# A change to a kernel

A Trainium2 kernel in Tile. Each change is traced through the code before it is run; then its result is given, and at the end why.

## The inputs

The reference program's inputs, by name, type and shape:

~~~text
x: float32 [4, 32, 128, 128]
L0_conv_norm1_w: float32 [1]
L0_conv_norm1_b: float32 [1]
L0_conv_Kcw: float32 [1, 32, 32, 17, 2]
L0_conv_Ksw: float32 [32, 1]
L0_conv_Qcw: float32 [1, 32, 32, 17, 2]
L0_conv_Qsw: float32 [32, 1]
L0_conv_Vcw: float32 [1, 32, 32, 17, 2]
L0_conv_Vsw: float32 [32, 1]
L0_conv_Pcw: float32 [32, 1, 64, 33, 2]
L0_conv_Psw: float32 [1, 32]
L0_conv_attn_w: float32 [1]
L0_conv_attn_b: float32 [1]
L0_conv_norm2_w: float32 [1]
L0_conv_norm2_b: float32 [1]
L0_conv_m0cw: float32 [1, 1, 64, 33, 2]
L0_conv_m0sw: float32 [1, 1]
L0_conv_m1cw: float32 [1, 1, 64, 33, 2]
L0_conv_m1sw: float32 [1, 1]
L0_conv_mon_w: float32 [1]
L0_conv_mon_b: float32 [1]
L1_attn_W1: float32 [256, 16]
L1_attn_b1: float32 [16]
L1_attn_w2: float32 [16, 1]
L1_attn_b2: float32 [1]
L1_ffn_router_w: float32 [128, 8]
L1_ffn_router_b: float32 [8]
L1_ffn_expert_w: float32 [8, 128, 128]
L1_ffn_expert_b: float32 [8, 128]
~~~

## The kernel

This version passes the check below. Parts that the changes do not touch are left out, as marked.

~~~python
import numpy as np
import concourse.bass as bass
import concourse.tile as tile
from concourse import mybir
from concourse.masks import make_identity
F32 = mybir.dt.float32
AF = mybir.ActivationFunctionType
ALU = mybir.AluOpType
AX = mybir.AxisListType
PSUM = bass.MemoryType.PSUM
P = 128
B, T, H, C = 4, 32, 128, 128
NH = 32
KX, KY = 64, 33
KA = 17
GI = 8
NPIX = H * C
A = 16
# ... lines 19 to 26 stand in the diff
B1, W2, RB = 11, 27, 43
NSMALL = 51
def _constants():
    w = np.arange(P)
    kx = np.concatenate([np.arange(32), np.arange(-32, 0)])
    ky = np.arange(KY)
    th = 2 * np.pi / P
    c, s = np.cos(th * np.outer(w, kx)), np.sin(th * np.outer(w, kx))
    rows = np.concatenate([c, -s, -c], 1)
    inv_rows = np.concatenate([c.T, -s.T], 0)
    angle = th * np.outer(w, ky)
    cc, cs = np.cos(angle), np.sin(angle)
    cols1 = np.concatenate([cc[:, 32:33], cs, cc, -cs], 1) / NPIX
    cols2 = np.concatenate([0 * cc[:, :1], -cc, cs, cc], 1) / NPIX
    twice = np.where(ky == 0, 1.0, 2.0)[:, None]
    re, im = twice * cc.T, -twice * cs.T
    inv_cols = np.concatenate([re, im], 0)
    p = np.arange(P)
    same = (p[:, None] % 32 == np.arange(32)[None, :]).astype(np.float64)
    block = (p[:, None] // 32 == np.arange(4)[None, :]).astype(np.float64)
    eye = np.eye(32)
    comb = np.zeros((4, 32, 3, 32))
    comb[0, :, 0], comb[3, :, 0] = eye, -eye
    comb[1, :, 1], comb[2, :, 1] = eye, eye
    comb[:, :, 2] = -comb[:, :, 0]
    halves = np.concatenate([np.eye(64), np.eye(64)], 0)
    group = (p[:, None] // 4 == p[None, :] // 4) / (4.0 * NPIX / C * T)
    of_group = p[:, None] // 4 == np.arange(32)[None, :]
    by_p = np.concatenate(
        [rows, inv_rows, cols1, cols2, same, block, comb.reshape(P, 96), halves, group, of_group / 4],
        1,
    )
    return by_p.astype(np.float32), inv_cols.astype(np.float32)
NX = 1 + 3 * KY
NCONST = 192 + 128 + 2 * NX + 32 + 4 + 96 + 64 + P + 32
NM = KX * KY
NK = 13
def _signs():
    groups = []
    a = 0
    for m in GROUP_SIZES:
        s = np.zeros((A + 1, 2**m), np.float32)
        for n in range(2**m):
            for i in range(m):
                s[a + i, n] = -1.0 if n >> i & 1 else 1.0
        groups.append(s)
        a += m
    groups[0][A] = 1.0
    return np.concatenate(groups, 1)
def _inv_std(nc, small, out, var, eps, nhalf):
    n = out.shape[1]
    ve = small.tile([P, n], F32, name="ve", tag=f"ve{n}")
    nc.vector.tensor_scalar(ve, var, eps, None, ALU.add)
    nc.gpsimd.tensor_tensor(out, ve, nhalf.to_broadcast([P, n]), ALU.pow)
def layer0(
    tc, x, kcw, qcw, vcw, pcw, m0cw, m1cw, mcol0, heads, small_row, by_p, inv_cols, dram, x1
):
    nc = tc.nc
    pools = [tc.tile_pool(name="l0_const", bufs=1), tc.tile_pool(name="l0_ps", bufs=2, space=PSUM)]
    pools.append(tc.tile_pool(name="l0_x", bufs=2))
    const, ps, images = (p.__enter__() for p in pools)
    def load(b):
        xt = images.tile([P, T, C], F32, name=f"x_{b}", tag="x")
        for g in range(0, T, GI):
            eng = nc.sync if g % 16 == 0 else nc.scalar
            eng.dma_start(out=xt[:, g : g + GI], in_=x[b, g : g + GI].rearrange("t w c -> w t c"))
        return xt
    loaded = load(0)
    cst = const.tile([P, NCONST], F32, name="cst")
    nc.sync.dma_start(out=cst, in_=by_p)
    icol = const.tile([2 * KY, P], F32, name="icol")
    nc.sync.dma_start(out=icol, in_=inv_cols)
    at = [0]
# ... lines 100 to 105 left out
    same, block = columns(32), columns(4)
    comb, halves, group, of_group = columns(96), columns(64), columns(P), columns(32)
    par = const.tile([P, NSMALL], F32, name="par")
    nc.sync.dma_start(out=par, in_=small_row.partition_broadcast(P))
    ident = const.tile([P, P], F32, name="ident")
    make_identity(nc, ident)
    mean_w = const.tile([P, P], F32, name="mean_w")
    nc.vector.memset(mean_w, 0.5 / P)
    ones = const.tile([P, P], F32, name="ones")
    nc.vector.memset(ones, 1.0)
    mcw, energy, cross = [], [], []
    for n, src in enumerate((m0cw, m1cw)):
        t = const.tile([P, KY, 2], F32, name=f"mcw{n}_raw")
        m = const.tile([P, 2], F32, name=f"mcol{n}")
        for half in range(2):
            rows_h = slice(half * KX, (half + 1) * KX)
            nc.scalar.dma_start(out=t[rows_h], in_=src)
            nc.scalar.dma_start(out=m[rows_h], in_=mcol0[n])
        w = const.tile([P, 2, KY], F32, name=f"mcw{n}")
        nc.vector.tensor_copy(w, t.rearrange("p y r -> p r y"))
        mcw.append(w)
        sq = const.tile([P, 2, KY], F32, name=f"msq{n}")
        nc.vector.tensor_mul(sq, w, w)
        en = const.tile([P, KY], F32, name=f"energy{n}")
        nc.vector.tensor_tensor(en, sq[:, 0], sq[:, 1], ALU.add)
        lone = const.tile([P, 1], F32, name=f"lone{n}")
        nc.vector.tensor_scalar(lone, en[:, 0:1], 0.5, None, ALU.mult)
        nc.vector.tensor_scalar(en, en, 2.0, None, ALU.mult)
        h = const.tile([P, 2], F32, name=f"hermitian{n}")
# ... lines 135 to 137 left out
        cr = const.tile([P, KY], F32, name=f"cross{n}")
# ... lines 139 to 146 left out
        energy.append(en)
        cross.append(cr)
    w_re = const.tile([P, KA, NH], F32, name="w_re")
    w_im = const.tile([P, KA, NH], F32, name="w_im")
    qk = const.tile([NH, NH], F32, name="qk")
    gb = const.tile([P, 2, 2, NM], F32, name="gb")
    hs = const.tile([NH, 4], F32, name="hs")
    nc.scalar.dma_start(out=hs, in_=heads)
    ks, qs, vs, psw = (hs[:, i : i + 1] for i in range(4))
    pv = const.tile([2 * NH, 1], F32, name="pv")
    nc.scalar.dma_start(out=pv[:NH], in_=heads[:, 2:3])
    nc.scalar.dma_start(out=pv[NH:], in_=heads[:, 2:3])
    psw2 = const.tile([2 * NH, 1], F32, name="psw2")
# ... lines 160 to 162 left out
    with tc.tile_pool(name="l0_prep", bufs=1) as prep:
        def padded(src, name):
            raw = prep.tile([NH, 32, KA, 2], F32, name=f"{name}_raw")
            nc.sync.dma_start(out=raw, in_=src)
            out = []
            for ri in range(2):
                t = prep.tile([NH, KX, KA], F32, name=f"{name}_{ri}")
# ... lines 170 to 179 left out
                out.append(t)
# ... lines 181 to 184 left out
        nc.vector.tensor_scalar(k_re, k_re, ks, None, ALU.add)
# ... lines 186 to 189 left out
        for part, (a, b, c, d, op) in enumerate(
# ... lines 191 to 194 left out
        ):
# ... lines 196 to 202 left out
            dst = (w_re, w_im)[part]
            for y0 in range(0, KA, 16):
                n = min(16, KA - y0)
                pt = ps.tile([P, 16, NH], F32, name="pt", tag="a")
                for y in range(n):
                    nc.tensor.transpose(
                        pt[:, y, :],
                        wd[:, y0 + y].rearrange("n h x -> n (h x)"),
                        ident[:NH, :NH],
                    )
                nc.vector.tensor_copy(dst[:, y0 : y0 + n], pt[:, :n])
        nc.vector.memset(w_re[96:97, 0], 0.0)
        qk1 = prep.tile([NH, 1], F32, name="qk1")
        nc.vector.tensor_scalar(qk1, qs, ks, 128.0, ALU.mult, ALU.mult)
        qkd = prep.tile([NH, NH], F32, name="qkd")
        nc.vector.tensor_scalar(qkd, ident[:NH, :NH], qk1, None, ALU.mult)
        ones_n = prep.tile([NH, NH], F32, name="ones_n")
        nc.vector.memset(ones_n, 1.0)
        pq = ps.tile([NH, NH], F32, name="pq", tag="a")
        nc.tensor.matmul(pq, ones_n, qkd, start=True, stop=True)
        nc.vector.tensor_copy(qk, pq)
        pw = prep.tile([NH, KX, KY, 2], F32, name="pw")
        nc.sync.dma_start(out=pw, in_=pcw)
        p1 = prep.tile([NH, KX, KA], F32, name="p1")
        nc.vector.tensor_scalar(p1, pw[:, :, :KA, 0], psw, None, ALU.add)
# ... lines 228 to 230 left out
        ):
            g = prep.tile([NH, KX, KY], F32, name=f"g{ri}")
            nc.vector.tensor_scalar(g, pw[:, :, :, ri], vs, None, ALU.mult)
            nc.vector.tensor_mul(t1, p1, b)
            nc.vector.tensor_mul(t2, pw[:, :, :KA, 1], d)
# ... lines 236 to 244 left out
    work = [
        tc.tile_pool(name="l0_big", bufs=1),
        tc.tile_pool(name="l0_grp", bufs=2),
        tc.tile_pool(name="l0_small", bufs=1),
    ]
    big, grp, small = (p.__enter__() for p in work)
    pools += work
# ... lines 252 to 258 left out
    def per_image(name):
        return small.tile([P, T], F32, name=name, tag=name)
    def scalars(op, name, a, b):
        out = per_image(name)
        if isinstance(b, float) or b.shape[1] == 1:
# ... lines 264 to 267 left out
    def inv_std(name, var, n=T):
        ve, r, t = (one(f"{name}{k}", n) for k in ("_ve", "", "_t"))
        nc.vector.tensor_scalar(ve, var, 1e-5, None, ALU.add)
        nc.scalar.activation(r, ve, AF.Ln)
        nc.scalar.activation(r, r, AF.Exp, scale=-0.5)
# ... lines 273 to 277 left out
    def stats(name, st):
        pk = small.tile([P, 2, T], F32, name="pk", tag="pk")
        sq = small.tile([P, T, 2], F32, name="pk_sq", tag="pk_sq")
        nc.vector.tensor_tensor(pk[:, 0], st[:, :, 1], st[:, :, 4], ALU.add)
        nc.vector.tensor_tensor(pk[:, 1], st[:, :, 2], st[:, :, 5], ALU.add)
        nc.vector.tensor_mul(sq, st[:, :, 1::3], st[:, :, 1::3])
        nc.vector.scalar_tensor_tensor(
            pk[:, 1], pk[:, 1], 1.0 / 64, sq[:, :, 0], ALU.mult, ALU.add
        )
        nc.vector.tensor_tensor(pk[:, 1], pk[:, 1], sq[:, :, 1], ALU.add)
        m = ps.tile([P, 2, T], F32, name="m", tag="wide")
        nc.tensor.matmul(m, mean_w, pk, start=True, stop=True)
        mean, var = per_image(f"{name}_mean"), per_image(f"{name}_var")
        nc.vector.tensor_copy(mean, m[:, 0])
        nc.vector.tensor_mul(var, mean, mean)
        nc.vector.tensor_tensor(var, m[:, 1], var, ALU.subtract)
        return mean, var
    def forward(images, c1, c2, take, change=None):
        n = c1.shape[1]
        z = grp.tile([P, GI, 192], F32, name="z", tag="z")
        for k in range(0, GI, 2):
            pz = ps.tile([P, 2, 192], F32, name="pz", tag="a")
            for j in range(2):
                nc.tensor.matmul(pz[:, j], images[k + j], rows, start=True, stop=True)
            evacuate(z[:, k : k + 2], pz)
        if change is not None:
            change(z)
        for k in range(0, GI, 4):
            px = ps.tile([P, 4, n], F32, name="px", tag="b")
# ... lines 307 to 310 left out
    def inverse(spec, take):
        for k in range(0, GI, 4):
            pv2 = ps.tile([2 * KY, 4, P], F32, name="pv2", tag="a")
            for j in range(4):
                nc.tensor.matmul(pv2[:, j], spec[:, k + j], inv, start=True, stop=True)
            v = grp.tile([2 * KY, 4, P], F32, name="v", tag="v", bufs=3)
            evacuate(v, pv2)
            four = ps.tile([P, 4, C], F32, name="four", tag="b")
# ... lines 319 to 325 left out
    def sums(name, matrix, src):
        m = ps.tile(list(src.shape), F32, name=name, tag="wide")
        nc.tensor.matmul(m, matrix, src, start=True, stop=True)
        return m
    def one(name, n=1):
        return small.tile([P, n], F32, name=name, tag=name)
    def image_sums(b, xt):
        s12 = ps.tile([P, 2, T], F32, name="s12", tag="wide")
        for g in GROUPS:
            xx2 = grp.tile([P, GI, C], F32, name="xx2", tag="pr", bufs=6)
            nc.scalar.activation(xx2, xt[:, g : g + GI], AF.Square)
            for t in range(GI):
                for k, src in enumerate((xt[:, g + t], xx2[:, t])):
                    nc.tensor.matmul(
                        s12[:, k, g + t : g + t + 1], src, ones[:, 0:1], start=True, stop=True
                    )
        sv = small.tile([P, 2, T], F32, name="sv", tag="sv")
# ... lines 343 to 345 left out
        mg = sums("mg", group, tot)
# ... lines 347 to 351 left out
        gr, _ = inv_std("gn_r", gv, 1)
        gs = one("gs")
        nc.vector.tensor_mul(gs, gm, gr)
        both = small.tile([P, 2, 32], F32, name="both", tag="both")
        nc.vector.tensor_scalar(both[:, 0], of_group, gr, None, ALU.mult)
        nc.vector.tensor_scalar(both[:, 1], of_group, gs, -1.0, ALU.mult, ALU.mult)
        by_group = small.tile([P, 2, 32], F32, name="by_group", tag="by_group")
        nc.vector.tensor_copy(by_group, sums("bg", ones, both))
        n = 1 + 2 * KY
        colg = small.tile([P, 2, n], F32, name="colg", tag="colg")
# ... lines 362 to 373 left out
        y12 = small.tile([P, 2, T], F32, name="y12", tag="y12")
# ... lines 375 to 380 left out
        my = sums("my", ones, y12)
# ... lines 382 to 385 left out
        yr, _ = inv_std("n1_r", yv)
# ... lines 387 to 389 left out
    for b in range(B):
        xt = loaded
        by_group, colg, m128, ysc = normed
        if b + 1 < B:
# ... lines 394 to 396 left out
        for g in GROUPS:
            def scaled(k, px):
                i = slice(g + k, g + k + 4)
# ... lines 400 to 405 left out
            forward([xt[:, g + t] for t in range(GI)], colg[:, 0], colg[:, 1], scaled, less_mean)
# ... lines 407 to 417 left out
        for part in range(2):
            nc.sync.dma_start(
                out=xd[:, part].rearrange("t x y -> x t y"),
                in_=xx[64 * part : 64 * part + 64, :, 1 + KY :],
            )
        xm = big.tile([P, 2 * KA, T], F32, name=f"xm_{b}", tag="rs")
        xp = ps.tile([P, KA, T], F32, name="xp", tag="wide")
# ... lines 425 to 431 left out
        so = ps.tile([T, T], F32, name="so", tag="wide")
# ... lines 433 to 437 left out
        sod = grp.tile([T, T, T], F32, name="sod", tag="pr", bufs=6)
        nc.vector.tensor_tensor(
            sod,
            ident[:T, :T].unsqueeze(2).to_broadcast([T, T, T]),
# ... lines 442 to 444 left out
        sp = ps.tile([P, T, 16], F32, name="sp", tag="b")
        for yy in range(KA):
            xs_p = xp[:, yy].unsqueeze(2).to_broadcast(tt)
            xs_s = xm[:, yy].unsqueeze(2).to_broadcast(tt)
            pa = grp.tile(tt, F32, name="pa", tag="pr", bufs=6)
            pb = grp.tile(tt, F32, name="pb", tag="pr", bufs=6)
            for k, t in enumerate((pa, pb)):
# ... lines 452 to 456 left out
            for j, (wt, pp, h) in enumerate(
                (w, p, h) for w, p in ((w_re, pa), (w_im, pb)) for h in range(2)
            ):
                nc.tensor.matmul(
                    sp[32 * j : 32 * j + 32],
                    wt[:, yy],
# ... lines 463 to 466 left out
        spt = grp.tile([P, T, 16], F32, name="spt", tag="v", bufs=3)
        nc.scalar.copy(spt, sp)
        nn = [2 * NH, T, 16]
        sc = ps.tile(nn, F32, name="sc", tag="wide")
# ... lines 471 to 485 left out
        ph = grp.tile(nn, F32, name="ph", tag="pr", bufs=6)
        mx = small.tile([2 * NH, 16], F32, name="mx", tag="mx")
        nc.vector.tensor_reduce(mx, sc.rearrange("n s t -> n t s"), AX.X, ALU.max)
        nc.vector.tensor_tensor(ph, sc, mx.unsqueeze(1).to_broadcast(nn), ALU.subtract)
        nc.scalar.activation(ph, ph, AF.Exp)
        sm = small.tile([2 * NH, 16], F32, name="sm", tag="mx")
# ... lines 492 to 510 left out
        for h in range(2):
            r = slice(32 * h, 32 * h + 32)
            cm = ps.tile([P, T, 16], F32, name="cm", tag="a")
            nc.tensor.matmul(cm, pv[r].to_broadcast([NH, P]), ph[r], start=True, stop=True)
            cd = grp.tile([P, T, 16], F32, name="cd", tag="v", bufs=3)
# ... lines 516 to 520 left out
        bd = small.tile([P, 4, T], F32, name="bd", tag="bd")
# ... lines 522 to 527 left out
        q = big.tile([P, T, C], F32, name=f"q_{b}", tag="q")
        def skips(c0):
            px = ps.tile([P, 4, P], F32, name="pxt", tag="a")
            for k in range(4):
                for j in range(4):
                    nc.tensor.matmul(
                        px[32 * j : 32 * j + 32, k],
                        xt[:, :, c0 + 4 * k + j],
                        ident,
# ... lines 537 to 539 left out
            xq = grp.tile([P, 4, P], F32, name="xq", tag="v", bufs=3)
            for k in range(4):
                g = c0 // 4 + k
                nc.scalar.activation(
# ... lines 544 to 547 left out
                    scale=by_group[:, 0, g : g + 1],
                )
            sk = ps.tile([P, 16, T], F32, name="sk", tag="b")
# ... lines 551 to 557 left out
        for x0 in range(0, KX, NK):
            nk = min(NK, KX - x0)
            m = nk * KY
            po = ps.tile([P, NK * KY], F32, name="po", tag="a")[:, :m]
            for i in range(4):
                xb = grp.tile([P, 2, NK * KY], F32, name="xb", tag="xb", bufs=4)[:, :, :m]
# ... lines 564 to 571 left out
                xw = ps.tile([P, 2, 512], F32, name="xw", tag="wide")[:, :, :m]
                for r in range(2):
                    nc.scalar.copy(xw[:, r], xb[:, r])
                for k in range(2):
                    for ri in range(2):
                        u = grp.tile([P, 2, NK * KY], F32, name="u", tag="pr", bufs=6)[:, :, :m]
# ... lines 578 to 582 left out
                        for r in range(2):
                            j = 2 * ri + r
                            nc.tensor.matmul(
                                po[32 * j : 32 * j + 32],
# ... lines 587 to 591 left out
                if i % 2 and at_c < C:
                    skips(at_c)
                    at_c += 16
            nc.scalar.copy(rs[:, x0 : x0 + nk].rearrange("p x y -> p (x y)"), po)
        yf = big.tile([P, T, 2, KY], F32, name=f"yf_{b}", tag="spec")
        for y0 in range(0, KY, 8):
            n = min(8, KY - y0)
            py = ps.tile([P, 8, 2, T], F32, name="py", tag="b")
            for k in range(n):
                for part in range(2):
                    nc.tensor.matmul(
                        py[64 * part : 64 * part + 64, k],
                        rs[:, :, y0 + k],
                        comb[:, 32 * part : 32 * part + 64],
# ... lines 606 to 609 left out
        st = grp.tile([P, T, 6], F32, name="st", tag="st")
        for g in GROUPS:
            def add_p(k, four):
                i = slice(g + k, g + k + 4)
                nc.vector.tensor_tensor(q[:, i], q[:, i], four, ALU.add)
                for t in range(g + k, g + k + 4):
                    nc.vector.bn_stats(st[:, t], q[:, t])
            inverse(yf[:, g : g + GI].rearrange("p t r y -> p t (r y)"), add_p)
        qm, qv = stats("q", st)
        qr, _ = inv_std("q_r", qv)
# ... lines 620 to 622 left out
        r2, _ = inv_std("r2", va)
        nc.vector.tensor_mul(r2, r2, ra)
        nc.vector.tensor_scalar(r2, r2, par[:, N2W : N2W + 1], None, ALU.mult)
        xr = xt
# ... lines 627 to 631 left out
        def spectra(layer, src):
# ... lines 633 to 640 left out
            for g in GROUPS:
                def weighted(k, px):
                    i = slice(g + k, g + k + 4)
                    part = grp.tile([P, 4, 2 * KY], F32, name="part", tag="part", bufs=3)
# ... lines 645 to 648 left out
                    nc.vector.tensor_tensor(
                        halves(part), halves(px[:, :, : 2 * KY]), over_modes(1), ALU.mult
                    )
                    nc.gpsimd.tensor_tensor(spec[:, i], spec[:, i], part, ALU.add)
                forward([src[:, g + t] for t in range(GI)], cols1[:, 1:], cols2[:, 1:], weighted)
            nc.vector.memset(spec[0:1, :, 0], 0.0)
            return spec, sq
        def weighed(name, sq, weights):
            t = big.tile([P, T, KY], F32, name="wsq", tag="xx")
            nc.vector.tensor_tensor(
                t, sq, weights.unsqueeze(1).to_broadcast([P, T, KY]), ALU.mult
# ... lines 660 to 662 left out
            m = ps.tile([P, T], F32, name="ms", tag="wide")
# ... lines 664 to 671 left out
        r0, ve = inv_std("r0", v0)
        hq = scalars(ALU.mult, "hq", ve, r0)
        nc.vector.tensor_scalar(hq, hq, par[:, S0 : S0 + 1], None, ALU.mult)
        hs0 = scalars(ALU.mult, "hs0", r0, r2)
# ... lines 676 to 678 left out
        gl = big.tile([P, T, C], F32, name=f"g_{b}", tag="y")
        st = grp.tile([P, T, 6], F32, name="st", tag="st")
        for g in GROUPS:
            def gelu(k, four):
                for j in range(4):
# ... lines 684 to 687 left out
                    nc.scalar.activation(
# ... lines 689 to 692 left out
                        scale=hs0[:, t : t + 1],
                    )
                    nc.vector.bn_stats(st[:, t], gl[:, t])
# ... lines 696 to 698 left out
        if b + 1 < B:
            normed = image_sums(b + 1, loaded)
        glm, glv = stats("gl", st)
        spec, sq = spectra(1, gl)
        v1 = weighed("v1", sq, energy[1])
        vc = weighed("vc", sq, cross[1])
        r1, _ = inv_std("r1", v1)
        s1 = par[:, S1 : S1 + 1]
        nc.vector.tensor_mul(vc, vc, r1)
        nc.vector.tensor_scalar(vc, vc, s1, 2.0, ALU.mult, ALU.mult)
        nc.vector.tensor_mul(v1, v1, r1)
        nc.vector.tensor_mul(v1, v1, r1)
        nc.vector.tensor_tensor(v1, v1, vc, ALU.add)
        nc.vector.tensor_scalar(vc, glv, s1, s1, ALU.mult, ALU.mult)
        nc.vector.tensor_tensor(v1, v1, vc, ALU.add)
        rm, _ = inv_std("rm", v1)
        nc.vector.tensor_scalar(rm, rm, par[:, MW : MW + 1], None, ALU.mult)
        c3 = scalars(ALU.mult, "c3", rm, r1)
        c2 = scalars(ALU.mult, "c2", rm, s1)
        cq = scalars(ALU.mult, "cq", ra, qm)
        cg = scalars(ALU.mult, "cg", c2, glm)
        nc.vector.tensor_tensor(cq, cq, cg, ALU.add)
        nc.vector.tensor_scalar(cq, cq, -1.0, par[:, AB : AB + 1], ALU.mult, ALU.add)
        nc.vector.tensor_scalar(cq, cq, par[:, MB : MB + 1], None, ALU.add)
        for g in GROUPS:
            i = slice(g, g + GI)
            for t in range(g, g + GI):
                nc.scalar.activation(
                    gl[:, t],
                    gl[:, t],
                    AF.Identity,
                    bias=cq[:, t : t + 1],
                    scale=c2[:, t : t + 1],
                )
            nc.gpsimd.tensor_tensor(xr[:, i], xr[:, i], gl[:, i], ALU.add)
            def last(k, four):
                for j in range(4):
                    t = g + k + j
                    nc.vector.scalar_tensor_tensor(
                        xr[:, t], four[:, j], c3[:, t : t + 1], xr[:, t], ALU.mult, ALU.add
                    )
            inverse(spec[:, i], last)
            nc.sync.dma_start(out=x1[b, i].rearrange("t w c -> w t c"), in_=xr[:, i])
    for p in reversed(pools):
        p.__exit__(None, None, None)
def layer1(tc, x1, w1t_in, signs, vec17, expert_w, expert_b, router_w, small_row, out):
    nc = tc.nc
    nblk = T
    pools = [
        tc.tile_pool(name="l1_const", bufs=1),
        tc.tile_pool(name="l1_keys", bufs=2),
        tc.tile_pool(name="l1_work", bufs=2),
        tc.tile_pool(name="l1_small", bufs=2),
        tc.tile_pool(name="l1_ps", bufs=1, space=PSUM),
    ]
    const, keys, work, small, ps = (p.__enter__() for p in pools)
    tc.keep_in_program_order(nc.scalar.preload_act_table_set("natural_log_exp_and_others"))
    ident = const.tile([P, P], F32, name="ident1")
    make_identity(nc, ident)
    par = const.tile([P, NSMALL], F32, name="par1")
    nc.sync.dma_start(out=par, in_=small_row.partition_broadcast(P))
    nhalf = const.tile([P, 1], F32, name="nhalf1")
    nc.vector.memset(nhalf, -0.5)
    wr = const.tile([P, NE], F32, name="wr")
# ... lines 763 to 771 stand in the diff
    nc.gpsimd.affine_select(
        out=later,
        in_=later,
        compare_op=ALU.is_gt,
        fill=0.0,
        base=0,
        pattern=[[1, P]],
        channel_multiplier=-1,
    )
    rank = const.tile([P, NE], F32, name="rank")
    for e in range(NE):
        nc.vector.memset(rank[:, e : e + 1], float(NE - e))
    centre = const.tile([P, P + 1], F32, name="centre")
    nc.vector.tensor_scalar(centre[:, :P], ident, 1.0 / C, None, ALU.subtract)
    nc.vector.memset(centre[:, P:], 1.0 / C)
    def misc(name):
        return ps.tile([P, 512], F32, name=name, tag="m")
    sg = const.tile([A + 1, P], F32, name="sg")
    nc.sync.dma_start(out=sg, in_=signs)
    w1t = const.tile([A, 2, P], F32, name="w1t")
    nc.sync.dma_start(out=w1t, in_=w1t_in)
    v17 = const.tile([A + 1, 2], F32, name="v17")
    nc.sync.dma_start(out=v17, in_=vec17)
    mq, mk = (const.tile([P, P], F32, name=n) for n in ("mq", "mk"))
    for s, dst in ((0, mq), (1, mk)):
        pm = misc("pm")
        nc.tensor.matmul(pm[:, :P], w1t[:, s], sg[:A], start=True, stop=True)
        nc.vector.tensor_copy(dst, pm[:, :P])
    pv = misc("pv")
    nc.tensor.matmul(pv[:, :2], sg, v17, start=True, stop=True)
    sgv = const.tile([P, 2], F32, name="sgv")
    nc.vector.tensor_copy(sgv, pv[:, :2])
# ... lines 804 to 884 stand in the diff
            for k in range(2):
# ... lines 886 to 901 stand in the diff
            )
        def greatest(top, hot):
            nc.vector.tensor_reduce(top, pb, AX.X, ALU.max)
            nc.vector.tensor_tensor(v, pb, over_e(top), ALU.is_equal)
            nc.vector.tensor_tensor(v, v, rank.unsqueeze(1).to_broadcast(fe), ALU.mult)
            nc.vector.tensor_reduce(vm, v, AX.X, ALU.max)
            nc.vector.tensor_tensor(hot, v, over_e(vm), ALU.is_equal)
        def first():
            greatest(top1, hot1)
            nc.vector.scalar_tensor_tensor(pb, hot1, -1e30, pb, ALU.mult, ALU.add)
        def second():
            greatest(top2, hot2)
            nc.vector.tensor_tensor(top2, top2, top1, ALU.subtract)
            nc.scalar.activation(top2, top2, AF.Exp)
        def weights():
            nc.vector.tensor_scalar(w1, top2, 1.0, None, ALU.add)
            nc.vector.reciprocal(w1, w1)
            nc.vector.tensor_tensor(top2, top2, w1, ALU.mult)
            nc.vector.tensor_tensor(hot1, hot1, over_e(w1), ALU.mult)
# ... lines 921 to 933 stand in the diff
                px, x2t[:, k * P : (k + 1) * P], we[:, e0 : e0 + 4], start=True, stop=True
            )
            xe = work.tile([P, 4, C], F32, name="xe", tag="xe")
            nc.vector.tensor_tensor(
                xe, px, wgt[:, k, e0 : e0 + 4].unsqueeze(2).to_broadcast([P, 4, C]), ALU.mult
            )
# ... lines 940 to 964 stand in the diff
    def begin(c):
        b, i0 = chunks[c]
        if i0 == 0:
            own = (keys.tile([P, nblk, C], F32, name=f"kx_{b}", tag="kx"),) + tuple(
                keys.tile([P, nblk * P], F32, name=f"{n}_{b}", tag=n) for n in ("ke", "kf")
            )
        else:
            own = state[c - 1][0]
        xc, qs, pieces = prepare(b, i0, own)
# ... lines 974 to 1010 stand in the diff
        )
# ... lines 1012 to 1083 stand in the diff
    import concourse.bacc as bacc
    from concourse.bass_utils import run_bass_kernel_spmd
    l0 = {k[8:]: np.asarray(v) for k, v in inputs.items() if k.startswith("L0_conv_")}
    l1 = {k[3:]: np.asarray(v) for k, v in inputs.items() if k.startswith("L1_")}
    by_p, inv_cols = _constants()
    row = [l0[k] for k in ("norm1_w", "norm1_b", "attn_w", "attn_b", "norm2_w", "norm2_b")]
    row += [l0["mon_w"], l0["mon_b"], l0["m0sw"], l0["m1sw"], l1["attn_b2"]]
    row += [l1["attn_b1"], l1["attn_w2"], l1["ffn_router_b"]]
    heads = [l0["Ksw"], l0["Qsw"], l0["Vsw"], l0["Psw"].reshape(NH, 1)]
    arrays = {
        "x": np.asarray(inputs["x"]),
        "kcw": l0["Kcw"][0],
        "qcw": l0["Qcw"][0],
        "vcw": l0["Vcw"][0],
        "pcw": l0["Pcw"][:, 0],
        "m0cw": l0["m0cw"][0, 0],
        "m1cw": l0["m1cw"][0, 0],
        "mcol0": np.stack([l0[k][0, 0, -np.arange(KX) % KX, 0] for k in ("m0cw", "m1cw")]),
        "heads": np.concatenate(heads, 1),
        "small_row": np.concatenate([r.reshape(-1) for r in row]),
        "by_p": by_p,
        "inv_cols": inv_cols,
        "w1t": np.transpose(l1["attn_W1"].reshape(2, P, A), (2, 0, 1)),
        "signs": _signs(),
        "vec17": np.stack(
            [
                np.concatenate([l1["attn_b1"].reshape(-1), np.zeros(1, np.float32)]),
                np.concatenate([l1["attn_w2"].reshape(-1), l1["attn_b2"].reshape(-1)]),
            ],
            1,
        ),
        "expert_w": l1["ffn_expert_w"],
        "expert_b": l1["ffn_expert_b"],
        "router_w": l1["ffn_router_w"],
    }
    arrays = {f"in_{k}": np.ascontiguousarray(v) for k, v in arrays.items()}
    nc = bacc.Bacc("TRN2", target_bir_lowering=False, num_devices=1)
    t = {
        k[3:]: nc.dram_tensor(k, v.shape, mybir.dt.from_np(v.dtype), kind="ExternalInput").ap()
        for k, v in arrays.items()
    }
    out = nc.dram_tensor("out", (B, T, H, C), F32, kind="ExternalOutput").ap()
    with tile.TileContext(nc) as tc, tc.tile_pool(
        name="dram", bufs=1, space=bass.MemoryType.DRAM
    ) as dram:
        x1 = dram.tile([B, T, H, C], F32, name="x1")
        layer0(
            tc,
            *(t[k] for k in ("x", "kcw", "qcw", "vcw", "pcw", "m0cw", "m1cw", "mcol0")),
            *(t[k] for k in ("heads", "small_row", "by_p", "inv_cols")),
            dram,
            x1,
        )
        layer1(
            tc,
            x1,
            *(t[k] for k in ("w1t", "signs", "vec17", "expert_w", "expert_b", "router_w", "small_row")),
            out,
        )
    r = run_bass_kernel_spmd(nc, [arrays], core_ids=[0])
    return r.results[0]["out"]
~~~

## The check

Each version is built for the chip and then run in the instruction-level simulator with its race detector on. The run must end, and the outputs must be finite and agree with the reference within bounds. A version can fail by a data race, a semaphore race, a deadlock, NaN or inf, wrong values, a read of memory that it has not written, or a refusal by the build. The simulator fills memory that was never written with NaN and refuses most reads of bytes that still belong to an earlier tile. Tile gives a tile its slot at its first write; tiles of one tag take their slots in the order in which the code first writes them, while other ready work may be reordered; a deadlock over slots is found when the kernel is built.

## Change 1, to the kernel above

~~~diff
--- before.py
+++ after.py
@@ -19,8 +19,6 @@
 GROUP_SIZES = (6, 5, 5)
 DSCALE = 128.0
 NE = 8
-IC = 1024
-NB = IC // P
 QC = 512
 QB = QC // P
 (N1W, N1B, AW, AB, N2W, N2B, MW, MB, S0, S1, B2) = range(11)
@@ -763,9 +761,9 @@
     nc.sync.dma_start(out=wr, in_=router_w)
     we = const.tile([P, NE, C], F32, name="we")
     nc.scalar.dma_start(out=we, in_=expert_w.rearrange("e d c -> d e c"))
-    ebd = const.tile([NB * NE, NB, C], F32, name="ebd")
+    ebd = const.tile([QB * NE, QB, C], F32, name="ebd")
     nc.gpsimd.memset(ebd, 0.0)
-    for k in range(NB):
+    for k in range(QB):
         nc.scalar.dma_start(out=ebd[k * NE : (k + 1) * NE, k], in_=expert_b)
     later = const.tile([P, P], F32, name="later")
     nc.gpsimd.memset(later, 1.0)
@@ -804,81 +802,76 @@
     kbias = sgv[:, 0:1]
     kmul = const.tile([P, 1], F32, name="kmul")
     nc.vector.tensor_scalar(kmul, sgv[:, 1:2], 1.0 / DSCALE, None, ALU.mult)
-    def norm_pieces(src, dst):
-        st = small.tile([P, NB, 6], F32, name="st", tag="ln_st")
-        mv = small.tile([P, NB, 2], F32, name="mv", tag="ln_mv")
-        r = small.tile([P, NB], F32, name="r", tag="ln_r")
-        def stats(k0):
-            for k in range(k0, k0 + 4):
-                nc.vector.bn_stats(st[:, k], src[:, k])
+    def norm_pieces(src, dst, st):
+        mv = small.tile([P, QB, 2], F32, name="mv", tag="ln_mv", bufs=3)
+        r = small.tile([P, QB], F32, name="r", tag="ln_r", bufs=3)
         def scale():
-            for k in range(NB):
+            for k in range(QB):
                 nc.vector.bn_aggr(mv[:, k], st[:, k])
             _inv_std(nc, small, r, mv[:, :, 1], 1e-5, nhalf)
-        def apply(k0):
-            for k in range(k0, k0 + 4):
+        def apply():
+            for k in range(QB):
                 nc.vector.tensor_scalar(
                     dst[:, k], src[:, k], mv[:, k, 0:1], r[:, k : k + 1], ALU.subtract, ALU.mult
                 )
-        return [
-            (False, lambda: stats(0)),
-            (False, lambda: stats(4)),
-            (False, scale),
-            (False, lambda: apply(0)),
-            (False, lambda: apply(4)),
-        ]
-    def transpose_half(src, xt, h):
+        return [(0.0, 1.0, scale), (0.0, 1.5, apply)]
+    def transpose(src, xt):
         pt = misc("pt")
-        for j in range(4):
-            nc.tensor.transpose(pt[:, j * P : (j + 1) * P], src[:, 4 * h + j, :], ident)
-        nc.vector.tensor_copy(xt[:, h * 512 : (h + 1) * 512], pt)
+        for j in range(QB):
+            nc.tensor.transpose(pt[:, j * P : (j + 1) * P], src[:, j, :], ident)
+        nc.vector.tensor_copy(xt, pt)
     def prepare(b, i0, own):
         kx, ke, kf = own
-        xc = work.tile([P, NB, C], F32, name="xc", tag="xc", bufs=5)
-        nc.sync.dma_start(out=xc, in_=x1[b, i0 : i0 + NB].rearrange("t w c -> w t c"))
-        xn = work.tile([P, NB, C], F32, name="xn", tag="xn", bufs=1)
-        xt = work.tile([P, IC], F32, name="xt", tag="xt", bufs=1)
-        qe, qf = (work.tile([P, IC], F32, name=n, tag=n) for n in ("qe", "qf"))
+        xc = work.tile([P, QB, C], F32, name="xc", tag="xc", bufs=8)
+        nc.sync.dma_start(out=xc, in_=x1[b, i0 : i0 + QB].rearrange("t w c -> w t c"))
+        xn = work.tile([P, QB, C], F32, name="xn", tag="xn", bufs=2)
+        xt = work.tile([P, QC], F32, name="xt", tag="xt", bufs=2)
+        qe, qf = (work.tile([P, QC], F32, name=n, tag=n, bufs=4) for n in ("qe", "qf"))
+        st = small.tile([P, QB, 6], F32, name="st", tag="ln_st", bufs=3)
+        i = slice(i0 * P, i0 * P + QC)
         def exchange(dst, src):
             nc.sync.dma_start(out=dst[:64], in_=src[64:])
             nc.sync.dma_start(out=dst[64:], in_=src[:64])
-        def plus_one():
-            nc.gpsimd.tensor_scalar(kx[:, i0 : i0 + NB], xn, 1.0, None, ALU.add)
-        def as_keys(h):
-            i = slice(i0 * P + h * 512, i0 * P + (h + 1) * 512)
+        def stats():
+            for k in range(QB):
+                nc.vector.bn_stats(st[:, k], xc[:, k])
+        def turn():
+            nc.gpsimd.tensor_scalar(kx[:, i0 : i0 + QB], xn, 1.0, None, ALU.add)
+            transpose(xn, xt)
+        def as_keys():
             pz = misc("pz")
-            nc.tensor.matmul(pz, mk, xt[:, h * 512 : (h + 1) * 512], start=True, stop=True)
+            nc.tensor.matmul(pz, mk, xt, start=True, stop=True)
             nc.scalar.activation(ke[:, i], pz, AF.Exp, bias=kbias)
-            ks = work.tile([P, 512], F32, name="ks", tag="ks", bufs=1)
+            ks = work.tile([P, QC], F32, name="ks", tag="ks", bufs=1)
             nc.vector.tensor_scalar(ks, ke[:, i], kmul, None, ALU.mult)
             exchange(kf[:, i], ks)
-        def as_queries(h):
-            i = slice(h * 512, (h + 1) * 512)
+        def as_queries():
             pz = misc("pz")
-            nc.tensor.matmul(pz, mq, xt[:, i], start=True, stop=True)
-            nc.scalar.activation(qe[:, i], pz, AF.Exp)
-            exchange(qf[:, i], qe[:, i])
-        norm = norm_pieces(xc, xn)
-        pieces = [(False, lambda: None)] * 2 + norm[:4]
-        pieces.append((True, lambda: (norm[4][1](), transpose_half(xn, xt, 0))))
-        pieces.append((True, lambda: (plus_one(), transpose_half(xn, xt, 1))))
-        for h in range(2):
-            pieces.append((True, lambda h=h: as_keys(h)))
-            pieces.append((True, lambda h=h: as_queries(h)))
+            nc.tensor.matmul(pz, mq, xt, start=True, stop=True)
+            nc.scalar.activation(qe, pz, AF.Exp)
+            exchange(qf, qe)
+        pieces = [(0.0, 0.8, stats)] + norm_pieces(xc, xn, st)
+        pieces += [(0.7, 0.7, turn), (0.95, 0.5, as_keys), (0.95, 0.0, as_queries)]
         return xc, (qe, qf), pieces
     def finish(b, i0, xc, att):
-        fe = [P, NB, NE]
+        fe = [P, QB, NE]
         def over_e(t):
             return t.unsqueeze(2).to_broadcast(fe)
         def stat(tag):
-            return small.tile([P, NB], F32, name=tag, tag=tag, bufs=1)
+            return small.tile([P, QB], F32, name=tag, tag=tag)
+        st = small.tile([P, QB, 6], F32, name="st", tag="ln_st", bufs=3)
+        x2 = work.tile([P, QB, C], F32, name="x2", tag="x2")
+        x2t = work.tile([P, QC], F32, name="x2t", tag="x2t")
+        pb, hot1, hot2, v, wgt = (
+            small.tile(fe, F32, name=n, tag=n) for n in ("pb", "hot1", "hot2", "hot_v", "wgt")
+        )
+        top1, top2, vm, w1 = (stat(n) for n in ("top1", "top2", "vm", "w1"))
+        wt = small.tile([QB * NE, P], F32, name="wt", tag="wt")
         def attention(k0):
             pa = misc("pa")[:, : 2 * (C + 1)].rearrange("p (k c) -> p k c", c=C + 1)
             for k in range(2):
-                q = (k0 + k) % QB * P
-                nc.tensor.matmul(
-                    pa[:, k], att[(k0 + k) // QB][:, q : q + P], centre, start=True, stop=True
-                )
+                q = (k0 + k) * P
+                nc.tensor.matmul(pa[:, k], att[:, q : q + P], centre, start=True, stop=True)
             rden = small.tile([P, 2, 1], F32, name="rden", tag="rden")
             nc.vector.tensor_scalar(rden, pa[:, :, C:], 1e-10, None, ALU.add)
             nc.vector.reciprocal(rden, rden)
@@ -886,16 +879,10 @@
                 nc.vector.scalar_tensor_tensor(
                     xc[:, k0 + k], pa[:, k, :C], rden[:, k], xc[:, k0 + k], ALU.mult, ALU.add
                 )
-        x2 = work.tile([P, NB, C], F32, name="x2", tag="x2", bufs=1)
-        x2t = work.tile([P, IC], F32, name="x2t", tag="x2t", bufs=1)
-        pb, hot1, hot2, v, wgt = (
-            small.tile(fe, F32, name=n, tag=n, bufs=1) for n in ("pb", "hot1", "hot2", "hot_v", "wgt")
-        )
-        top1, top2, vm, w1 = (stat(n) for n in ("top1", "top2", "vm", "w1"))
-        wt = small.tile([NB * NE, P], F32, name="wt", tag="wt", bufs=1)
+                nc.vector.bn_stats(st[:, k0 + k], xc[:, k0 + k])
         def logits():
-            pl = misc("pl")[:, : NB * NE].rearrange("p (k e) -> p k e", e=NE)
-            for k in range(NB):
+            pl = misc("pl")[:, : QB * NE].rearrange("p (k e) -> p k e", e=NE)
+            for k in range(QB):
                 nc.tensor.matmul(pl[:, k], x2t[:, k * P : (k + 1) * P], wr, start=True, stop=True)
             nc.vector.tensor_tensor(
                 pb, pl, par[:, RB : RB + NE].unsqueeze(1).to_broadcast(fe), ALU.add
@@ -921,13 +908,13 @@
             nc.vector.tensor_tensor(hot2, hot2, over_e(top2), ALU.mult)
             nc.vector.tensor_add(wgt, hot1, hot2)
         def weights_t():
-            pw = misc("pw")[: NB * NE, :P]
+            pw = misc("pw")[: QB * NE, :P]
             nc.tensor.transpose(pw, wgt.rearrange("p k e -> p (k e)"), ident)
             nc.vector.tensor_copy(wt, pw)
-        def biases(k0):
+        def biases():
             pe = misc("pe").rearrange("p (k c) -> p k c", c=C)
-            nc.tensor.matmul(pe, wt, ebd[:, k0 : k0 + 4], start=True, stop=True)
-            nc.vector.tensor_tensor(xc[:, k0 : k0 + 4], xc[:, k0 : k0 + 4], pe, ALU.add)
+            nc.tensor.matmul(pe, wt, ebd, start=True, stop=True)
+            nc.vector.tensor_tensor(xc, xc, pe, ALU.add)
         def experts(k, e0):
             px = misc("px").rearrange("p (e c) -> p e c", c=C)
             nc.tensor.matmul(
@@ -940,25 +927,26 @@
             nc.vector.tensor_tensor(xe[:, 0:2], xe[:, 0:2], xe[:, 2:4], ALU.add)
             nc.gpsimd.tensor_tensor(xe[:, 0], xe[:, 0], xe[:, 1], ALU.add)
             nc.gpsimd.tensor_tensor(xc[:, k], xc[:, k], xe[:, 0], ALU.add)
-            if k == NB - 1 and e0:
-                nc.sync.dma_start(out=out[b, i0 : i0 + NB].rearrange("t w c -> w t c"), in_=xc)
-        pieces = [(True, lambda k=k: attention(k)) for k in range(0, NB, 2)]
-        pieces += norm_pieces(xc, x2)
-        pieces += [(True, lambda h=h: transpose_half(x2, x2t, h)) for h in range(2)]
-        pieces += [(True, logits), (False, first), (False, second), (False, weights)]
-        pieces += [(True, weights_t)]
-        pieces += [(True, lambda k=k: biases(k)) for k in range(0, NB, 4)]
+            if k == QB - 1 and e0:
+                nc.sync.dma_start(out=out[b, i0 : i0 + QB].rearrange("t w c -> w t c"), in_=xc)
+        pieces = [(0.7, 1.5, lambda k=k: attention(k)) for k in range(0, QB, 2)]
+        pieces += norm_pieces(xc, x2, st)
+        pieces += [(0.7, 0.7, lambda: transpose(x2, x2t)), (1.0, 0.3, logits)]
+        pieces += [(0.0, 1.1, first), (0.0, 1.1, second), (0.0, 1.1, weights)]
+        pieces += [(0.3, 0.2, weights_t), (0.95, 0.7, biases)]
         pieces += [
-            (True, lambda k=k, e=e: experts(k, e)) for k in range(NB) for e in range(0, NE, 4)
+            (0.95, 1.1, lambda k=k, e=e: experts(k, e))
+            for k in range(QB)
+            for e in range(0, NE, 4)
         ]
         return pieces
-    chunks = [(b, i0) for b in range(B) for i0 in range(0, nblk, NB)]
+    chunks = [(b, i0) for b in range(B) for i0 in range(0, nblk, QB)]
     units = []
+    first_unit = []
     for c, (b, i0) in enumerate(chunks):
-        for h in range(2):
-            last = i0 + h * QB + QB - 1
-            for jb in range(last + 1):
-                units.append((c, h, jb, max(0, jb - (i0 + h * QB)) * P, jb == last))
+        first_unit.append(len(units))
+        for jb in range(i0 + QB):
+            units.append((c, jb, max(0, jb - i0) * P, jb == i0 + QB - 1))
     state = {}
     sums = {}
     live = {}
@@ -974,37 +962,35 @@
         state[c] = (own, xc, qs)
         return pieces
     def operands(u, part):
-        c, h, jb, lo, _ = units[u]
+        c, jb, lo, _ = units[u]
         k, q = state[c][0][1 + part], state[c][2][part]
         j = slice(jb * P, (jb + 1) * P)
-        i = slice(h * QC + lo, (h + 1) * QC)
         for g, r0, n in ((0, 0, 64), (1, 64, 32), (2, 96, 32)):
             r0 = (r0 + 64 * part) % P
-            yield g, k[r0 : r0 + n, j], q[r0 : r0 + n, i]
+            yield g, k[r0 : r0 + n, j], q[r0 : r0 + n, lo:]
     def products(u):
         todo = []
-        if u < len(units):
-            d = ps.tile([P, 3, 512], F32, name="d", tag="d")
-            live[u, "d"] = d
-            todo.append([(d[:, g, units[u][3] :], g, k, q) for g, k, q in operands(u, 0)])
-        if 0 <= u - 1 < len(units):
-            n = ps.tile([P, 1, 512], F32, name="n0", tag="n0"), ps.tile(
-                [P, 2, 512], F32, name="n1", tag="n1"
-            )
-            live[u - 1, "n"] = n
-            dst = (n[0][:, 0], n[1][:, 0], n[1][:, 1])
-            todo.append([(dst[g][:, units[u - 1][3] :], g, k, q) for g, k, q in operands(u - 1, 1)])
+        for part, v in ((0, u), (1, u - 1)):
+            if 0 <= v < len(units):
+                n = "dn"[part]
+                t = ps.tile([P, 1, 512], F32, name=f"{n}0", tag=f"{n}0"), ps.tile(
+                    [P, 2, 512], F32, name=f"{n}1", tag=f"{n}1"
+                )
+                live[v, n] = t
+                dst = (t[0][:, 0], t[1][:, 0], t[1][:, 1])
+                lo = units[v][2]
+                todo.append([(dst[g][:, lo:], g, k, q) for g, k, q in operands(v, part)])
         for groups in ((0,), (1, 2)):
             for part in todo:
                 for o, g, k, q in part:
                     if g in groups:
                         nc.tensor.matmul(o, k, q, start=True, stop=True)
     def attend(u):
-        c, h, jb, lo, is_last = units[u]
+        c, jb, lo, is_last = units[u]
         kx = state[c][0][0]
         if jb == 0:
-            sums[c, h] = ps.tile([P, 512], F32, name="po", tag="o")
-        po = sums[c, h]
+            sums[c] = ps.tile([P, 512], F32, name="po", tag="o")
+        po = sums[c]
         e = live.pop((u, "e"))
         nc.tensor.matmul(
             po[:, lo:], kx[:, jb], e[:, lo:], start=jb == 0, stop=is_last, skip_group_check=True
@@ -1012,72 +998,80 @@
         if is_last:
             att = work.tile([P, QC], F32, name="att", tag="att", bufs=5)
             nc.vector.tensor_copy(att, po)
-            sums[c, h] = att
-    starts = []
-    u0 = 0
-    for c in range(1, len(chunks)):
-        starts.append((max(0, u0 - 4), c))
-        u0 += sum(1 for v in units if v[0] == c - 1)
-    for _, piece in begin(0):
+            sums[c] = att
+    groups = (slice(0, 1), slice(1, 3))
+    n_units = len(units)
+    waiting = [1]
+    to_end, under_way, before = [], [], []
+    for _, _, piece in begin(0):
         piece()
-    todo, ending = [], []
     with tc.manual_schedule():
-        for u in range(len(units) + 4):
+        for u in range(n_units + 5):
             products(u)
-            if u < len(units):
-                lo = units[u][3]
+            if u < n_units:
+                lo = units[u][2]
                 r = work.tile([P, 3, QC], F32, name="r", tag="r", bufs=3)
                 live[u, "r"] = r
                 d = live.pop((u, "d"))
-                nc.scalar.activation(r[:, :, lo:], d[:, :, lo:], AF.Ln, scale=1.0 / DSCALE)
-            if 0 <= u - 1 < len(units):
+                nc.scalar.activation(r[:, 0:1, lo:], d[0][:, :, lo:], AF.Ln, scale=1.0 / DSCALE)
+            if 0 <= u - 1 < n_units:
                 v = u - 1
-                lo = units[v][3]
-                r, n = live.pop((v, "r")), live.pop((v, "n"))
-                for g, part in ((slice(0, 1), n[0]), (slice(1, 3), n[1])):
-                    nc.vector.tensor_tensor(r[:, g, lo:], part[:, :, lo:], r[:, g, lo:], ALU.mult)
+                lo1 = units[v][2]
+                rv, n = live.pop((v, "r")), live.pop((v, "n"))
+                for g, part in zip(groups, n):
+                    nc.vector.tensor_tensor(
+                        rv[:, g, lo1:], part[:, :, lo1:], rv[:, g, lo1:], ALU.mult
+                    )
                 e = work.tile([P, QC], F32, name="e", tag="e", bufs=5)
                 live[v, "e"] = e
-                nc.gpsimd.tensor_tensor(e[:, lo:], r[:, 0, lo:], r[:, 1, lo:], ALU.add)
-                nc.gpsimd.tensor_tensor(e[:, lo:], e[:, lo:], r[:, 2, lo:], ALU.add)
-            if u < len(units):
-                lo = units[u][3]
-                r = live[u, "r"]
+                nc.gpsimd.tensor_tensor(e[:, lo1:], rv[:, 0, lo1:], rv[:, 1, lo1:], ALU.add)
+                nc.gpsimd.tensor_tensor(e[:, lo1:], e[:, lo1:], rv[:, 2, lo1:], ALU.add)
+            if 0 <= u - 3 < n_units:
+                c, jb, lo3, _ = units[u - 3]
+                e = live[u - 3, "e"]
+                nc.scalar.activation(e[:, lo3:], e[:, lo3:], AF.Exp)
+                if jb >= chunks[c][1]:
+                    nc.gpsimd.tensor_tensor(
+                        e[:, lo3 : lo3 + P], e[:, lo3 : lo3 + P], later, ALU.mult
+                    )
+            if u < n_units:
+                nc.scalar.activation(r[:, 1:3, lo:], d[1][:, :, lo:], AF.Ln, scale=1.0 / DSCALE)
                 nc.scalar.activation(r[:, :, lo:], r[:, :, lo:], AF.Exp, scale=-1.0)
-            if 0 <= u - 2 < len(units):
-                c, h, jb, lo, _ = units[u - 2]
-                e = live[u - 2, "e"]
-                nc.scalar.activation(e[:, lo:], e[:, lo:], AF.Exp)
-                if jb >= chunks[c][1] + h * QB:
-                    nc.gpsimd.tensor_tensor(e[:, lo : lo + P], e[:, lo : lo + P], later, ALU.mult)
-            if 0 <= u - 4 < len(units):
-                attend(u - 4)
-                c, h, _, _, is_last = units[u - 4]
-                if is_last and h == 1:
-                    ending.append(c)
-            if starts and u >= starts[0][0] and not todo:
-                todo = begin(starts.pop(0)[1])
-            if ending and not isinstance(ending[0], list):
-                c = ending[0]
-                ending[0] = finish(*chunks[c], state[c][1], [sums[c, h] for h in range(2)])
-            uses_pe = False
-            if todo:
-                uses_pe, piece = todo.pop(0)
-                piece()
-            for _ in range(2 if len(ending) > 1 else 1):
-                if ending and ending[0] and not (uses_pe and ending[0][0][0]):
-                    pe, piece = ending[0].pop(0)
-                    uses_pe = uses_pe or pe
+            if 0 <= u - 5 < n_units:
+                attend(u - 5)
+                if units[u - 5][3]:
+                    to_end.append(units[u - 5][0])
+            if not before and waiting[0] < len(chunks):
+                c = waiting[0]
+                if u >= first_unit[max(0, c - 2)]:
+                    before = [(0.0, 0.0, lambda: None)] * 2 + begin(c)
+                    waiting[0] += 1
+            while len(under_way) < 2 and to_end:
+                c = to_end.pop(0)
+                under_way.append(finish(*chunks[c], state[c][1], sums[c]))
+            backlog = len(under_way) + len(to_end)
+            pe, dve = 0.0, 0.0
+            if before:
+                left = max(1, first_unit[waiting[0] - 1] - 1 - u)
+                for _ in range(-(-len(before) // left)):
+                    t, v, piece = before.pop(0)
                     piece()
-                    if not ending[0]:
-                        ending.pop(0)
-                        break
-        while ending:
-            if not isinstance(ending[0], list):
-                c = ending[0]
-                ending[0] = finish(*chunks[c], state[c][1], [sums[c, h] for h in range(2)])
-            for _, piece in ending.pop(0):
-                piece()
+                    pe, dve = pe + t, dve + v
+            more = 0.35 * max(0, backlog - 1)
+            for pieces in under_way:
+                t, v, piece = pieces[0]
+                if pe + t <= 1.0 + more and dve + v <= 2.0 + more:
+                    pieces.pop(0)
+                    piece()
+                    pe, dve = pe + t, dve + v
+            under_way = [p for p in under_way if p]
+        while under_way or to_end:
+            while len(under_way) < 2 and to_end:
+                c = to_end.pop(0)
+                under_way.append(finish(*chunks[c], state[c][1], sums[c]))
+            for pieces in under_way:
+                pieces.pop(0)[2]()
+            under_way = [p for p in under_way if p]
     for p in reversed(pools):
         p.__exit__(None, None, None)
 def kernel(**inputs):
~~~

### Trace

1. Hunks in order.
- Constants: `IC` and `NB` go; `QC = 512` and `QB = 4` stay.
- `ebd` becomes `[32, 4, 128]`.
- `norm_pieces` takes `st`; `mv` and `r` get 3 slots. `transpose` and `prepare` handle 4 blocks: `xc` 8 slots, `xn`/`xt` 2, `qe`/`qf` 4, `ln_st` 3.
- `finish` works on 4 blocks with pool-default 2 slots for `x2`, `x2t`, `pb`, `wgt`, `wt` and the like; pieces become (pe, dve, function).
- Units lose `h`; there are 32 chunks, and `first_unit` is new.
- `products` splits PSUM tag `d` into `d0` and `d1`; `attend` keys `sums` by `c`.
- The main loop uses `u-3` for Exp, `u-5` for attend, and new piece pacing with two endings at once.

2. Names and shapes. No printed line still uses `NB` or `IC`. `ebd` rows run `k*8:(k+1)*8` for k = 0..3, ending at 32, its partition count. `wgt` is `[128,4,8]`, so its transpose is `[32,128]`, matching `pw = misc("pw")[: QB * NE, :P]` and `wt`. `biases` multiplies `wt` (K=32) by `ebd` (512 columns): one bank. `pa` needs 2*129 = 258 columns, also inside one bank. Unit tuples have four fields, and `operands`, `attend` and the loop all unpack four or index 0, 2 and 3. These close.

3. PSUM. `l1_ps` has one buffer per tag: m 1, d0 1, d1 2, n0 1, n1 2, o 1, in total 8 banks, which is exactly 8. Is any bank shared by TensorE row tiles? Groups write `t[0][:, 0]`, `t[1][:, 0]`, `t[1][:, 1]`, each its own 2 KiB bank, and d and n have separate tiles. The Trainium skill's PSUM page warns about different row tiles in one bank; here none coincide. Closed.

4. SBUF. `xc` goes from 5*4 KiB to 8*2 KiB; `qe`/`qf` stay 16 KiB; `xn`, `xt`, `x2`, `x2t` stay 4 KiB each; `ebd` halves. `wt` gains 512 bytes. The total shrinks.

5. Pipeline slots. `d` is written in `products(u)`; `d[0]` and `d[1]` are read by the two Ln calls in the same trip, before `products(u+1)`. `n` for u-1 is written and read at trip u. `r` lives from u to u+1: two of 3 slots. `e(v)` is first written at trip v+1, Exp at v+3, last read in `attend` at v+5. At trip u the new `e(u-1)` coexists with u-2..u-5: five tiles, `bufs=5`; `e(u-6)` was read in trip u-1. Exactly enough, with no wait on a later line.

6. Order inside a trip. Is `r[:, 1:3]` filled before the full-width Exp? `nc.scalar.activation(r[:, 1:3, lo:], d[1]...)` precedes `r[:, :, lo:]` Exp, and `r[:, 0:1]` came earlier. `d` and `r` are still this trip's, because the u-1 block uses `rv`. The multiplier `n` reads `rv` one trip after Exp. Masking follows the Exp of `e(u-3)` and precedes attend at u-5. For a diagonal block, jb = i0+3 gives lo = 384, and `lo3 + P` = 512 stays in range.

7. Accumulation. jb = 0 always has lo = 0, so `start=jb == 0` covers all 512 columns; later partial widths add. In chunk 0, units are jb 0..3 with lo 0,128,256,384, and the last copies `po` to `att`. The next chunk's jb = 0 comes one trip later. Closed.

8. Are operands prepared in time? Per batch, chunks have 4,8,...,32 units; `first_unit` is 0,4,12,24,40,60,84,112, then 144. `before` holds 2 + 6 = 8 pieces. c=1 begins at u=0: left = 3, so 3 pieces; u=1, left = 2, so 3; u=2, left = 1, so 2. All are done before `products(4)`. c=2 begins at u=3, left = 8, one per trip, done at u=10; its units start at 12. c=10 begins at 144, left = 11, done at 151, while its units start at 156. c=9 is prepared back around 112. In general left reaches 1 at `first_unit[c]-2`, which flushes everything. Closed.

9. `qe`/`qf` slots. Chunk c starts no earlier than `first_unit[c-2]`, so c-3 has its last `products` use at that trip and `as_queries` comes later. At most four are live, with `bufs=4`. Keys: two batches, two slots; batch b+1 begins two chunks before the end of b.

10. Does `xc` overrun 8 slots where chunks are short? This would deadlock, since the load would wait on a store traced later. A tight place is batch 0 to 1; the same crowding of short chunks recurs at each later batch change. Chunk 7 enters `to_end` at u = 143+5 = 148, 8 at 152, 9 at 160, 10 at 172. Preparations run 144-151 (c=10), 152-159 (11), 160-167 (12), 168-175 (13); c=14 waits for u ≥ 184.
Chunk 7's 19 pieces: at 148-151 attention (0.7, 1.5) exceeds the budget beside apply, turn, keys and queries. 152, 153 attention; 154 scale; 157 apply (0.7+1.5 = 2.2 ≤ 2.35); 160 transpose; 161 logits; 162-164 the selection; 165 `weights_t`; 166-167 blocked; 168 biases; 169-176 the eight experts. So 7 ends at 176. When c=13 loads at 168, live are 7..13, seven tiles. At 184, chunk 7 is gone, giving at most 8..14. Fits. Early, c=7 loads at 60 and c=8 at 84, and chunk 0 entered at u=8, so it is long finished.

11. Other finish slots. At most two endings are under way, and tags with 2 slots serve each. Could the second overtake the first? Both have the same piece list and the first is tried first; at equal position, a piece refused to the first is refused to the second, since pe and dve have not fallen. So no. `ln_st`, `ln_mv`, `ln_r`: one preparation plus two endings, three slots. `att`: chunk 8's is last read by its second attention at 161, 9's is written at 160, 10's at 172; below 5.

12. Data flow in `finish`. `attention` writes `xc[:, k0+k]` and then `bn_stats` reads it; two pieces cover k = 0..3 before `scale`. `apply` fills `x2` before `transpose`. `biases` changes `xc` only after that. The store runs at k = 3, e0 = 4, the last piece. GpSimd touches only `xn`, `kx`, `xe`, `xc`, `e`, `later` and `ones`-like SBUF tiles, never PSUM, which the skill's PSUM page forbids it. All `misc` tiles of the pieces are written and read within one piece, so the single `m` slot cannot cross pieces.

13. End of run. `range(n_units + 5)` lets `attend` reach the last unit; the final loop drains `to_end` and both lists, dropping empty ones. Nothing is left unstored.

14. Correction to step 12: `ones` belongs to the first layer; the claim on GpSimd operands stands without it.

15. Weighing. No fault found. The riskiest new access is the `xc` load at `begin(c)` around u = 168-184, closed by `u >= first_unit[max(0, c - 2)]` with `bufs=8`; next is `e` with exactly 5 slots. The forecast is a pass, with residual doubt about slot handling under the manual schedule.

Verdict before the run: it passes the check (chance of passing: 87 in 100).

### Result

The version passed the check. It also gave the right result on a Trainium2 chip.

## Why change 1 passed

A near version deadlocked:

~~~text
DeadlockException: Deadlock detected!
Tile xc_19070 (needed by I-19071, InstDMACopy from kernel.py::826) is waiting for a slot of tag 'xc' (without tag= or offset=, a tile's tag is its name) of pool 'l1_work' (bufs=9); all of that tag's slots are held by xc_14500, xc_14745, xc_15236, xc_15846, xc_16565, xc_17379, xc_18327, xc_18580, xc_18828.
Tile n0_19187 (needed by I-19190, InstMatmult from kernel.py::987) is waiting for a slot of tag 'n0' (without tag= or offset=, a tile's tag is its name) of pool 'l1_ps' (bufs=1); all of that tag's slots are held by n0_19159.
If the tiles on a line above must be live at the same time, raise bufs= for their tag or give some of them another tag.
[cut]
~~~

From that version to this one:

~~~diff
--- before.py
+++ after.py
@@ -823,5 +823,5 @@
     def prepare(b, i0, own):
         kx, ke, kf = own
-        xc = work.tile([P, QB, C], F32, name="xc", tag="xc", bufs=9)
+        xc = work.tile([P, QB, C], F32, name="xc", tag="xc", bufs=8)
         nc.sync.dma_start(out=xc, in_=x1[b, i0 : i0 + QB].rearrange("t w c -> w t c"))
         xn = work.tile([P, QB, C], F32, name="xn", tag="xn", bufs=2)
@@ -997,5 +997,5 @@
         )
         if is_last:
-            att = work.tile([P, QC], F32, name="att", tag="att", bufs=6)
+            att = work.tile([P, QC], F32, name="att", tag="att", bufs=5)
             nc.vector.tensor_copy(att, po)
             sums[c] = att
@@ -1050,11 +1050,19 @@
                 c = to_end.pop(0)
                 under_way.append(finish(*chunks[c], state[c][1], sums[c]))
+            backlog = len(under_way) + len(to_end)
             pe, dve = 0.0, 0.0
-            for pieces in [before] + under_way:
-                if pieces and (not pe or pe + pieces[0][0] <= 1.0) and dve + pieces[0][1] < 2.3:
-                    t, v, piece = pieces.pop(0)
+            if before:
+                left = max(1, first_unit[waiting[0] - 1] - 1 - u)
+                for _ in range(-(-len(before) // left)):
+                    t, v, piece = before.pop(0)
                     piece()
-                    pe += t
-                    dve += v
+                    pe, dve = pe + t, dve + v
+            more = 0.35 * max(0, backlog - 1)
+            for pieces in under_way:
+                t, v, piece = pieces[0]
+                if pe + t <= 1.0 + more and dve + v <= 2.0 + more:
+                    pieces.pop(0)
+                    piece()
+                    pe, dve = pe + t, dve + v
             under_way = [p for p in under_way if p]
         while under_way or to_end:
~~~

The place that could most easily have broken is the slot supply of `xc`. `begin(c)` issues the load at once, and the slot comes back only with the last expert piece, which stores `xc` to `out`. Under `manual_schedule` a load that waits for a store placed later in program order on the same engine, here `nc.sync`, cannot be rescued.

The near version had more slots, `bufs=9` against 8, and still deadlocked, so the slot count is not the cure. Its gate `u >= first_unit[max(0, c - 2)]` is also the same. What differs is the pacing. The near version used a fixed budget, `pe + pieces[0][0] <= 1.0` and `dve + pieces[0][1] < 2.3`, so an expert piece could not share a trip with another tensor-heavy piece.

The new code has `more = 0.35 * max(0, backlog - 1)`, so endings speed up when they pile up. Recounted: chunk 7 stores at trip 176, and seven `xc` tiles are live at trip 168.

The message shows nine `xc` holders and a tenth load waiting. Likely the DVE piece `stats` then waits on that load, so the multiply that frees `n0_19159` stays behind it, and `n0_19187` waits too. Which chunks held the nine slots is not printed. The deciding rule, slots held until the last use, comes from the code and the message.

The trace in hindsight. The forecast was right. Step 10 decided it: its hand run, recounted with the backlog allowance, gives the same trips, 152 to 176, and at most seven tiles for eight slots.

Step 15 is false where it says the load is "closed by `u >= first_unit[max(0, c - 2)]`": that gate also stands in the near version, which deadlocked with nine slots; the pacing with `more` is needed too.

Step 12 is false in "GpSimd touches only": it also takes, among others, `rv`, `ve`, `nhalf`, `ebd` and the `r` of `norm_pieces`, all in SBUF, so the conclusion holds. Its `ones` was withdrawn in step 14.

The result settles the doubt about slots under the manual schedule, including `e` with exactly five.

To carry over. When hand-paced pieces free a tile whose next load is issued by a separate gate, run the pacing budget through the trips where short chunks crowd together and count live tiles there; an extra slot does not replace endings that keep up.
